# A change to a kernel

A Trainium2 kernel in raw Bass. Each change is traced through the code before it is run; then its result is given, and at the end why.

## The inputs

From the reference program:

~~~python
kernel_name = 'mk_flamingo_gated_d2_seqx_r8_19c38b'
~~~

The reference program's inputs, by name, type and shape:

~~~text
x: float32 [8, 128, 512]
ctx_4096: float32 [8, 128, 512]
mask_1x1xSxS2_ff0: float32 [1, 1, 128, 128]
g_xattn: float32 [2]
g_ffn: float32 [2]
L0_xattn_q_proj_w: float32 [4096, 512]
L0_xattn_k_proj_w: float32 [1024, 512]
L0_xattn_v_proj_w: float32 [1024, 512]
L0_xattn_o_proj_w: float32 [512, 4096]
L0_xattn_q_norm_w: float32 [128]
L0_xattn_k_norm_w: float32 [128]
L0_ffn_up: float32 [16, 32, 128]
L0_ffn_down: float32 [16, 128, 32]
L0_ffn_perm: int32 [512]
L1_xattn_Wt: float32 [128, 128]
L1_xattn_Wp: float32 [128, 128]
L1_xattn_Wg: float32 [128, 128]
L1_xattn_Wz: float32 [128, 16]
L1_xattn_gn_w: float32 [128]
L1_xattn_gn_b: float32 [128]
L1_ffn_gate_w: float32 [8, 512]
L1_ffn_gate_b: float32 [8]
L1_ffn_expert_w: float32 [8, 512, 512]
L1_ffn_expert_b: float32 [8, 512]
~~~

## The kernel

This version passes the check below. Parts that the changes do not touch are left out, as marked.

~~~python
from contextlib import ExitStack
import concourse.bass as bass
from concourse.bass import IndirectOffsetOnAxis
from concourse import mybir
F32 = mybir.dt.float32
F32R = mybir.dt.float32r
I32 = mybir.dt.int32
ALU = mybir.AluOpType
ACT = mybir.ActivationFunctionType
LN_EXP_SET = "natural_log_exp_and_others"
AX_X = mybir.AxisListType.X
P = 128
B = 8
HB = B // 2
D = 512
KT = D // P
T = B * P
HG = 4
G = 8
UNITS = G * B
# ... lines 21 to 27 stand in the diff
WARM2 = 2
SORTED = B + E - 1
def reached(eng, sem, value):
    if not (isinstance(value, int) and value <= 0):
        eng.wait_ge(sem, value)
def per_block(col, n):
    return col.unsqueeze(2).to_broadcast([P, col.shape[1], n])
def blocks(ap, k=HG):
    return ap.rearrange("p (k n) -> p k n", k=k)
def newton_rsqrt(eng, sem, count, half, seed, tmp, out, three_halves):
    eng.tensor_tensor(tmp, seed, seed, ALU.mult).then_inc(sem, 1)
    eng.wait_ge(sem, count + 1)
    eng.tensor_tensor(tmp, tmp, half, ALU.mult).then_inc(sem, 1)
    eng.wait_ge(sem, count + 2)
    eng.tensor_tensor(tmp, three_halves[:, 0:tmp.shape[1]], tmp, ALU.subtract).then_inc(sem, 1)
    eng.wait_ge(sem, count + 3)
    return eng.tensor_tensor(out, seed, tmp, ALU.mult)
def layernorm_stats(dve, s, b, step, count):
    dve.bn_stats(s.bn[:, b, :], s.x[:, b, :]).then_inc(step, 1)
    dve.wait_ge(step, count + 1)
    return dve.bn_aggr(s.mv[:, b, :], s.bn[:, b, :])
def updates_with_stats(dve, s, update, updated, bn_done, mv_done, xval_done):
    for i in range(B + 2):
        if i < B:
            update(i).then_inc(updated, 1)
        if 1 <= i <= B:
            dve.wait_ge(updated, i)
            dve.bn_stats(s.bn[:, i - 1, :], s.x[:, i - 1, :]).then_inc(bn_done, 1)
        if i >= 2:
            dve.wait_ge(bn_done, i - 1)
            dve.bn_aggr(s.mv[:, i - 2, :], s.bn[:, i - 2, :]).then_inc(mv_done, 1)
        if i in (HB + 1, B + 1):
            layernorm_half_var(dve, s, mv_done, i - 1, i // B).then_inc(xval_done, 1)
def negated_shift(dve, s, cols, rstd, shift):
    return dve.scalar_tensor_tensor(out=shift[:, cols], in0=s.mv[:, cols, 0], scalar=-1.0, in1=rstd[:, cols],
                                    op0=ALU.mult, op1=ALU.mult)
def layernorm_half_var(dve, s, step, count, c=None):
    cols = slice(0, B) if c is None else slice(c * HB, (c + 1) * HB)
    dve.wait_ge(step, count)
    return dve.tensor_scalar(s.xval[:, cols], s.mv[:, cols, 1], EPS, 0.5, ALU.add, ALU.mult)
class Mem:
    def __init__(self, nc, ctx):
        self.nc, self.ctx, self.sems = nc, ctx, []
    def sb(self, name, shape, dt=F32):
        return self.ctx.enter_context(self.nc.sbuf_tensor(name, shape, dt))
    def sem(self, name):
        self.sems.append(self.nc.alloc_semaphore(name))
        return self.sems[-1]
    def clear_sems(self):
        self.nc.clear_and_free_semaphores(self.sems)
        self.nc.all_engine_barrier()
def project_kv(nc, d, s):
    with ExitStack() as ctx:
# ... lines 81 to 85 left out
        xln = m.sb("xln1", [P, 2, D])
# ... lines 87 to 99 left out
        bn, mv = s.bn, s.mv
        xval = m.sb("xval1", [P, B])
        xseed = m.sb("xseed1", [P, B])
        xtmp = m.sb("xtmp1", [P, B])
        xrstd = m.sb("xrstd1", [P, B])
# ... lines 105 to 107 left out
        w_ld = [m.sem(f"kvw_ld{i}") for i in range(2)]
# ... lines 109 to 118 left out
        newton, rstd_done = m.sem("k_newton"), m.sem("k_rstd_done")
# ... lines 120 to 123 left out
        xval_done, xln_ln, xseed_done = m.sem("xval1_done"), m.sem("xln1_ln"), m.sem("xseed1_done")
        xrstd_done, xln_done = m.sem("xrstd1_done"), m.sem("xln1_done")
        xT_done, xT_hi_done, xT_lo_done = m.sem("xT1_done"), m.sem("xT1_hi_done"), m.sem("xT1_lo_done")
        kv_ps = s.ps[0:3]
        kT_ps = s.ps[3:5]
        xT_ps = s.ps[5:7]
# ... lines 130 to 132 left out
        stage = ExitStack()
        block = stage.enter_context(nc.Block())
# ... lines 135 to 214 left out
        def _(pool):
            pool.memset(s.c15[:, :], 1.5).then_inc(s.c15_set, 1)
            pool.wait_ge(s.c15_set, 1)
            for i in range(NK):
                pool.wait_ge(sumsq_done, i + 1)
                reached(pool, rstd_done, i)
                pool.tensor_scalar(val[:, i % 2, :], ss[:, i % 2, :], 0.5 / P, 0.5 * EPS, ALU.mult, ALU.add)\
                    .then_inc(newton, 1)
                pool.wait_ge(seed_done, i + 1)
                pool.wait_ge(newton, 4 * i + 1)
                reached(pool, k_scaled, i - 1)
                newton_rsqrt(pool, newton, 4 * i + 1, val[:, i % 2, :], seed[:, i % 2, :], tmp[:, i % 2, :],
                             rstd[:, i % 2, :], s.c15).then_inc(rstd_done, 1)
            pool.wait_ge(xseed_done, 1)
            newton_rsqrt(pool, newton, 4 * NK, xval[:, :], xseed[:, :], xtmp[:, :], xrstd[:, :], s.c15)\
                .then_inc(xrstd_done, 1)
# ... lines 231 to 336 left out
def attention(nc, d, s):
    with ExitStack() as ctx:
# ... lines 339 to 371 left out
        sum_scaled, x_done, x_step = m.sem("sum_scaled"), m.sem("x1_done"), m.sem("x1_step")
# ... lines 373 to 375 left out
        newton, rstd_done = m.sem("q_newton"), m.sem("q_rstd_done")
# ... lines 377 to 379 left out
        exp_done, rsum_done, p_done = m.sem("exp_done"), m.sem("rsum_done"), m.sem("p_done")
# ... lines 381 to 404 left out
        stage = ExitStack()
        block = stage.enter_context(nc.Block())
# ... lines 407 to 533 left out
        def _(dve):
# ... lines 535 to 554 left out
            def q_scale(u, b, g, odd):
                dve.wait_ge(rstd_done, u + 1)
                reached(dve, qT_done, u - 1)
                dve.tensor_tensor(blocks(q_sb[:, b % 2, :]), blocks(q_ps[b % 2][:, :]),
                                  per_block(rstd[:, b % 2, :], P), ALU.mult).then_inc(q_scaled, 1)
# ... lines 560 to 572 left out
            def x_stats(u, b, g, odd):
                if isinstance(g, int) and g == G - 1:
                    dve.wait_ge(x_done, b + 1)
# ... lines 576 to 580 left out
        def _(pe):
# ... lines 582 to 607 left out
            def p_transpose(u, b, g, odd):
                pe.wait_ge(p_done, u + 1)
# ... lines 610 to 630 left out
                pe.matmul(oT_ps[:, :], v_lo[:, b, :], pT_hi[:, :], start=False, stop=False)
                pe.matmul(oT_ps[:, :], v_hi[:, b, :], pT_lo[:, :], start=False, stop=True).then_inc(pv_done, 1)
# ... lines 633 to 731 stand in the diff
                for i in range(HG):
# ... lines 733 to 909 stand in the diff
            act.activation(yln[:, :], yval[:, :], ACT.Ln, scale=2.0).then_inc(yln_done, 1)
            act.wait_ge(yln_done, 1)
# ... lines 912 to 931 stand in the diff
                dve.wait_ge(y_done, b + 1)
# ... lines 933 to 978 stand in the diff
        m = Mem(nc, ctx)
        xln = s.g
        mv, xval, xseed = s.mv, s.xval, m.sb("xseed4", [P, B])
        xtmp, xrstd, xshift = m.sb("xtmp4", [P, B]), m.sb("xrstd4", [P, B]), m.sb("xshift4", [P, B])
# ... lines 983 to 1000 left out
        xT = [s.hid[:, c * KT:(c + 1) * KT, :] for c in range(2)]
# ... lines 1002 to 1009 left out
        bn_done, mv_done = m.sem("bn4_done"), m.sem("mv4_done")
        x3_done, xval_done, xshift_done = m.sem("x3_done"), m.sem("xval4_done"), m.sem("xshift4_done")
        ones_set = m.sem("ones_set")
        xln_ln, xseed_done, xrstd_done = m.sem("xln4_ln"), m.sem("xseed4_done"), m.sem("xrstd4_done")
        newton, xln_done = m.sem("newton4"), [m.sem(f"xln4_done{c}") for c in range(2)]
        xT_done, xT_copied = m.sem("xT4_done"), m.sem("xT4_copied")
        logit_done, gate_step, hot_done = m.sem("logit_done"), m.sem("gate_step"), m.sem("hot_done")
        hot_summed, rank_done, count_done = m.sem("hot_summed"), m.sem("rank_done"), m.sem("count_done")
        pos_done, tile_done, scattered = m.sem("pos_done"), m.sem("tile_done"), m.sem("scattered")
# ... lines 1019 to 1023 left out
        y_done, y_copied = m.sem("ey_done"), m.sem("ey_copied")
        y_stored = [m.sem(f"y_stored{i}") for i in range(2)]
        gathered, x_done, stored = [m.sem(f"gathered{b}") for b in range(B)], m.sem("x4_done"), m.sem("stored")
        xT_ps, logit_ps, rank_ps, hotT_ps = [s.ps[i] for i in (0, 1, 4, 5)], s.ps[2], s.ps[3], s.ps[4:6]
        gateT_ps, count_ps = s.ps[6:8], s.ps[0]
        bias_ps = s.ps[6:8]
        xsT_ps, y_ps = s.ps[0:2], s.ps[3:5]
# ... lines 1031 to 1047 left out
        stage = ExitStack()
        block = stage.enter_context(nc.Block())
        @block.sync
        def _(sp):
            sp.wait_ge(gate_w_set, 1)
            for dst, src in ((gate_w[:, :, 0:E], d.gate_w), (fold[:, :], d.fold), (gate_b[:, :], d.gate_b), (eid[:, :], d.eid),
                             (rows_before[:, :], d.rows_before), (upto[:, :, :], d.upto), (exp_b[:, :], d.exp_b)):
                sp.dma_start(dst, src).then_inc(small_ld, 16)
            sp.wait_ge(zero_set, 1)
            sp.dma_start(d.sorted_x.rearrange("t p n -> p t n"),
                         zero[:, :].unsqueeze(1).to_broadcast([P, SORTED, D])).then_inc(zero_stored, 16)
            sp.wait_ge(scattered, 16 * B)
            def load(t, slot, r):
                reached(sp, xsT_done, t - 1)
                sp.dma_start(xs[:, slot, :], d.sorted_x[t, :, :]).then_inc(xs_ld[slot], 16)
            def store(t, slot, r):
                sp.wait_ge(y_copied, t + 1)
                sp.dma_start(d.sorted_y[t, :, :], ys[:, slot, :]).then_inc(y_stored[slot], 16)
            run(sp, [(load, 2), (store, -1)])
            for b in range(B):
                sp.wait_ge(x_done, b + 1)
                sp.dma_start(d.out[:, b, :], s.x[:, b, :]).then_inc(stored, 16)
            sp.wait_ge(stored, 16 * B)
# ... lines 1071 to 1078 left out
            def normalise(b):
                act.activation(xln[:, b, :], s.x[:, b, :], ACT.Identity, bias=xshift[:, b:b + 1],
                               scale=xrstd[:, b:b + 1]).then_inc(xln_done[0], 1)
            def copy_xT(b):
                act.wait_ge(xT_done, b + 1)
                act.activation(xT[b // HB][:, :, (b % HB) * P:(b % HB + 1) * P], blocks(xT_ps[b % 4][:, :]), ACT.Copy)\
                    .then_inc(xT_copied, 1)
# ... lines 1086 to 1255 left out
        def _(pe):
# ... lines 1257 to 1259 left out
            def transpose_x(b):
                pe.wait_ge(xln_done[b // HB], b % HB + 1)
                reached(pe, xT_copied, b - 3)
                for kt in range(KT):
                    last = pe.transpose(xT_ps[b % 4][:, kt * P:(kt + 1) * P], xln[:, b, kt * P:(kt + 1) * P],
                                        s.ident[:, :])
                last.then_inc(xT_done, 1)
            def gates(c):
                pe.wait_ge(xT_copied, HB * (c + 1))
# ... lines 1269 to 1303 left out
            for b in range(B):
                pe.wait_ge(hotT_copied, b // HB + 1)
# ... lines 1306 to 1319 left out
            def multiply(t, slot, r):
# ... lines 1321 to 1323 left out
                for kt in range(KT):
                    pe.wait_ge(w_lo_done[kt // 2], 2 * t + kt % 2 + 1)
                    cols = slice(kt * P, (kt + 1) * P)
# ... lines 1327 to 1329 left out
                last.then_inc(y_done, 1)
# ... lines 1331 to 1334 left out
def flamingo(nc, a, out):
    d = Names()
    d.x = a["x"].rearrange("b t n -> t b n")
    d.ctx = a["ctx"].rearrange("b t n -> t b n")
    d.out = out.rearrange("b t n -> t b n")
    d.ctxT = a["ctxT"]
    d.kv_w = [a["kw_l"][0], a["kw_l"][1], a["vw_l"][0], a["vw_l"][1], a["wq_l"][0]]
# ... lines 1342 to 1348 stand in the diff
    d.gate_w, d.gate_b = a["gate_w_l"], a["gate_b"].to_broadcast([P, E])
    d.eid = a["iota"].to_broadcast([P, SORTED])
    d.fold = a["fold"]
# ... lines 1352 to 1360 stand in the diff
    d.sorted_y_rows = d.sorted_y.rearrange("t p n -> (t p) n")
    d.v_scr = nc.dram_tensor("v_scr", (G, P, B, P), F32, kind="Internal").ap()
    with ExitStack() as ctx:
        m = Mem(nc, ctx)
        s = Names()
        s.ps = [ctx.enter_context(nc.psum_tensor(f"bank{i}", [P, D], F32)) for i in range(8)]
        s.x = m.sb("x_sb", [P, B, D])
        s.xT_hi, s.xT_lo = m.sb("xT_hi", [P, KT, T], F32R), m.sb("xT_lo", [P, KT, T], F32R)
        s.ident = m.sb("ident_sb", [P, P])
        s.gates, s.tgates = m.sb("gates", [P, 4]), m.sb("tgates", [P, 4])
        s.eps, s.eps_set = m.sb("eps", [P, 1]), m.sem("eps_set")
        s.c15, s.c15_set = m.sb("three_halves", [P, B]), m.sem("three_halves_set")
        s.acc = m.sb("acc", [P, B, D])
        s.ctx_nat = m.sb("ctx_nat", [P, B, D])
        s.bn, s.mv, s.xval = m.sb("bn", [P, B, 6]), m.sb("mv", [P, B, 2]), m.sb("xval", [P, B])
# ... lines 1376 to 1384 left out
        s.z, s.g = s.acc, m.sb("g_sb", [P, B, D])
        s.group_mean, s.zmv = m.sb("group_mean", [P, P]), m.sb("zmv", [P, B, 2])
# ... lines 1387 to 1398 stand in the diff
    import concourse.bacc as bacc
    from concourse.bass_utils import run_bass_kernel_spmd
    i = {k: np.asarray(v) for k, v in inputs.items()}
    wz = i["L1_xattn_Wz"].reshape(8, 16, 16)
    wzT = np.zeros((P, P), np.float32)
    for g in range(8):
        wzT[16 * g:16 * g + 16, 16 * g:16 * g + 16] = wz[g].T
    arrays = {
# ... lines 1407 to 1409 left out
        "kw_l": i["L0_xattn_k_proj_w"].reshape(2, D, KT, P).transpose(0, 3, 2, 1),
        "vw_l": i["L0_xattn_v_proj_w"].reshape(2, D, KT, P).transpose(0, 3, 2, 1),
        "wq_l": i["L0_xattn_q_proj_w"].reshape(G, D, KT, P).transpose(0, 3, 2, 1),
        "wo_l": i["L0_xattn_o_proj_w"].reshape(D, G, HG, P).transpose(1, 3, 2, 0),
        "q_norm": i["L0_xattn_q_norm_w"].reshape(P, 1),
        "k_norm": i["L0_xattn_k_norm_w"].reshape(P, 1),
# ... lines 1416 to 1424 stand in the diff
        "wgT": i["L1_xattn_Wg"].T,
        "wpT": i["L1_xattn_Wp"].T,
        "gn_w": i["L1_xattn_gn_w"].reshape(P, 1),
        "gn_b": i["L1_xattn_gn_b"].reshape(P, 1),
        "gate_w_l": i["L1_ffn_gate_w"].reshape(E, KT, P).transpose(2, 1, 0),
        "gate_b": i["L1_ffn_gate_b"].reshape(1, E),
# ... lines 1431 to 1447 left out
~~~

## The check

Each version is built for the chip and then run in the instruction-level simulator with its race detector on. The run must end, and the outputs must be finite and agree with the reference within bounds. A version can fail by a data race, a semaphore race, a deadlock, NaN or inf, wrong values, a read of memory that it has not written, or a refusal by the build. The simulator fills memory that was never written with NaN and refuses most reads of bytes that still belong to an earlier tile.

## Change 1, to the kernel above

~~~diff
--- before.py
+++ after.py
@@ -21,7 +21,6 @@
 E = 8
 FH = 16
 FD = D // FH
-P3 = 3 * FD
 HALF = 512
 EPS = 1e-5
 WARM = 10
@@ -633,99 +632,119 @@
             run(pe, [(scores, 0), (q_proj, 2), (q_transpose, 1), (p_transpose, -1), (o_proj, -2), (values, -1)])
         stage.close()
         m.clear_sems()
-def feed_forward(nc, d, s):
+def middle(nc, d, s):
     with ExitStack() as ctx:
         m = Mem(nc, ctx)
-        xln = m.sb("xln2", [P, 2, D])
         mv, xval, xseed = s.mv, s.xval, m.sb("xseed2", [P, B])
         xtmp, xrstd, xshift = m.sb("xtmp2", [P, B]), m.sb("xrstd2", [P, B]), m.sb("xshift2", [P, B])
-        rows_i, rows_f = m.sb("rows_i", [P3, FH], I32), m.sb("rows_f", [P3, FH])
-        lo_rows, rows = m.sb("lo_rows", [P3, FH]), m.sb("rows", [P3, FH], I32)
         perm_col = m.sb("perm_col", [P, KT], I32)
-        up_space, up = m.sb("up_raw", [P, FH, P]), m.sb("up", [P3, FH, P], F32R)
-        up_raw = up_space[0:P3, :, :]
-        down = m.sb("down", [P, D])
-        xg = m.sb("xg", [P3, FH, T])
+        up, down = m.sb("up", [P, KT, P]), m.sb("down", [P, D])
         hid = s.hid
-        yT, yU = up_space[:, :, :].rearrange("p h m -> p (h m)").rearrange("p (i t) -> p i t", i=2), s.yU
+        xln2 = s.hid
+        plane = lambda e: s.exp_w[:, e:e + 2, :, :].rearrange("p e k n -> p (e k n)").rearrange("p (k t) -> p k t", k=KT)
+        xT = yU = plane(0)
+        xg = yT = plane(2)
         wt, wzT, wgT, mT = m.sb("wt", [P, P]), m.sb("wzT", [P, P]), m.sb("wgT", [P, P]), m.sb("mT", [P, P])
         zbn = m.sb("zbn", [P, B, 6])
         dev = m.sb("dev", [P, B])
         gn_w, gn_b = m.sb("gn_w", [P, 1]), m.sb("gn_b", [P, 1])
-        col_ld, col_step = m.sem("col_ld"), m.sem("col_step")
-        rows_ld, up_ld, down_ld, w_ld = m.sem("rows_ld"), m.sem("up_ld"), m.sem("down_ld"), m.sem("l1w_ld")
-        rows_step, rows_done = m.sem("rows_step"), m.sem("rows_done")
+        xln = m.sb("xln3", [P, HB, D])
+        prod = m.sb("prod", [P, 2, D])
+        row, att, yval = m.sb("att_row", [P, B]), m.sb("att", [P, B]), m.sb("yval", [P, B])
+        yln, yseed, ytmp, yrstd = (m.sb(n, [P, B]) for n in ("yln", "yseed", "ytmp", "yrstd"))
+        l1w_ld, perm_ld, up_ld = m.sem("l1w_ld"), m.sem("perm_ld"), m.sem("updown_ld")
+        wg_ld, col_ld, wp_ld = m.sem("wg_ld"), m.sem("col_ld"), m.sem("wp_ld")
         xln_ln, xseed_done, xrstd_done = m.sem("xln2_ln"), m.sem("xseed2_done"), m.sem("xrstd2_done")
         newton, xshift_done = m.sem("newton2"), m.sem("xshift2_done")
         xln_done = [m.sem(f"xln2_done{i}") for i in range(2)]
-        xT_done, xT_hi_done, xT_lo_done = m.sem("xT2_done"), m.sem("xT2_hi_done"), m.sem("xT2_lo_done")
-        xT_stored = m.sem("xT2_stored")
-        gathered = [m.sem(f"head_gathered{h}") for h in range(FH)]
-        up_hi_done, up_lo_done = m.sem("up_hi_done"), m.sem("up_lo_done")
+        xT_done, xT_copied = m.sem("xT2_done"), [m.sem(f"xT2_copied{i}") for i in range(2)]
+        xT_stored = [m.sem(f"xT2_stored{c}") for c in range(2)]
+        gathered = [m.sem(f"xg_gathered{n}") for n in range(2 * KT)]
         up_done, gelu_done, down_done = m.sem("up_done"), m.sem("gelu_done"), m.sem("down_done")
         yT_copied = m.sem("yT_copied")
-        scattered = [m.sem(f"yT_scattered{jt}") for jt in range(KT)]
+        scattered = [m.sem(f"yT_scattered{c}") for c in range(2)]
+        yU_ld = [m.sem(f"yU_ld{c}") for c in range(2)]
         mT_done, mT_copied = m.sem("mT_done"), m.sem("mT_copied")
-        z_done, z_copied, g_done, g_copied = m.sem("z_done"), m.sem("z_copied"), m.sem("g_done"), m.sem("g_copied")
-        zstat_step, gmean_done = m.sem("zstat_step"), m.sem("gmean_done")
-        dev_step, gvar_done = m.sem("dev_step"), m.sem("gvar_done")
-        xT_ps, z_ps, up_ps, yT_ps = [s.ps[i] for i in (0, 1, 4, 5)], s.ps[6:8], s.ps[2:6], s.ps[6:8]
-        g_ps = s.ps[4:6]
-        mT_ps, sm_ps = s.ps[2], s.ps[0]
+        z_done, z_copied = m.sem("z_done"), [m.sem(f"z_copied{i}") for i in range(2)]
+        g_done, g_copied = m.sem("g_done"), m.sem("g_copied")
+        zbn_done, zmv_done, gmean_done = m.sem("zbn_done"), m.sem("zmv_done"), m.sem("gmean_done")
+        dev_step, gvar_done, gvar_copied = m.sem("dev_step"), m.sem("gvar_done"), m.sem("gvar_copied")
+        col_step = m.sem("col_step")
+        y_done, x_done, xval_done = m.sem("y_done"), m.sem("x2_done"), m.sem("xval3_done")
+        bn_done, mv_done = m.sem("bn3_done"), m.sem("mv3_done")
+        xln3_ln, xseed3_done, xrstd3_done = m.sem("xln3_ln"), m.sem("xseed3_done"), m.sem("xrstd3_done")
+        newton3, xshift3_done, xln3_done = m.sem("newton3"), m.sem("xshift3_done"), m.sem("xln3_done")
+        p_done, row_done, att_done = m.sem("pp_done"), m.sem("row_done"), m.sem("att_done")
+        att_step, yval_done = m.sem("att_step"), m.sem("yval_done")
+        yln_done, yseed_done, yrstd_done = m.sem("yln_done"), m.sem("yseed_done"), m.sem("yrstd_done")
+        res_done, ctx_scaled, centred = m.sem("res_done"), m.sem("ctx_scaled"), m.sem("centred")
+        xT_ps, z_ps, mT_ps = [s.ps[i] for i in (0, 1, 4, 5)], s.ps[6:8], s.ps[2]
+        up_ps, yT_ps, g_ps, sm_ps = s.ps[2:6], s.ps[0:2], s.ps[6], s.ps[7]
+        y_ps, p_ps = [s.ps[i] for i in (6, 0, 1)], s.ps[2:6]
         PACKS = 2 * KT
+        ZD = (0, 1, 2, 4, 6)
+        ZA = (3, 5, 7)
+        def z_copied_to(eng, b):
+            eng.wait_ge(z_copied[0] if b in ZD else z_copied[1], (ZD if b in ZD else ZA).index(b) + 1)
         stage = ExitStack()
         block = stage.enter_context(nc.Block())
         @block.sync
         def _(sp):
-            for dst, src in ((wt, d.wt), (wzT, d.wzT), (wgT, d.wgT), (s.group_mean, d.group_mean)):
-                sp.dma_start(dst[:, :], src).then_inc(w_ld, 16)
-            for dst, src in ((gn_w, d.gn_w), (gn_b, d.gn_b), (s.wpT, d.wpT)):
-                sp.dma_start(dst[:, :], src).then_inc(col_ld if dst is not s.wpT else s.wp_ld, 16)
-            for part in range(3):
-                sp.dma_start(rows_i[part * FD:(part + 1) * FD, :], d.perm_heads).then_inc(rows_ld, 16)
-            sp.dma_start(perm_col[:, :], d.perm_col).then_inc(rows_ld, 16)
-            for part in range(3):
-                sp.dma_start(up_raw[part * FD:(part + 1) * FD, :, :], d.up).then_inc(up_ld, 16)
-            sp.dma_start(down[:, :], d.down).then_inc(down_ld, 16)
-            for b in range(0, B, 2):
-                tok = slice(b * P, (b + 2) * P)
-                for part, (xT, done) in enumerate(((s.xT_hi, xT_hi_done), (s.xT_lo, xT_lo_done))):
-                    sp.wait_ge(done, b + 2)
-                    sp.dma_start(d.xT_scr[part, :, :, tok].rearrange("k p n -> p k n"),
-                                 xT[:, :, tok].bitcast(F32)).then_inc(xT_stored, 16)
-            for jt in range(KT):
-                sp.wait_ge(scattered[jt], 16)
+            for dst, src in ((wt, d.wt), (wzT, d.wzT)):
+                sp.dma_start(dst[:, :], src).then_inc(l1w_ld, 16)
+            sp.dma_start(perm_col[:, :], d.perm_col).then_inc(perm_ld, 16)
+            sp.dma_start(up[:, :, :], d.up).then_inc(up_ld, 16)
+            sp.dma_start(down[:, :], d.down).then_inc(up_ld, 16)
+            for dst, src in ((wgT, d.wgT), (s.group_mean, d.group_mean)):
+                sp.dma_start(dst[:, :], src).then_inc(wg_ld, 16)
+            for dst, src in ((gn_w, d.gn_w), (gn_b, d.gn_b)):
+                sp.dma_start(dst[:, :], src).then_inc(col_ld, 16)
+            sp.dma_start(s.wpT[:, :], d.wpT).then_inc(wp_ld, 16)
             for c in range(2):
-                half = slice(c * HALF, (c + 1) * HALF)
-                sp.dma_start(yU[:, :, half], d.yT_scr[:, half].rearrange("(k p) n -> p k n", p=P))\
-                    .then_inc(s.yU_ld[c], 16)
+                for pair in range(2):
+                    for i in range(2):
+                        sp.wait_ge(xT_copied[i], 2 * c + pair + 1)
+                    tok = slice(c * HALF + pair * 2 * P, c * HALF + (pair + 1) * 2 * P)
+                    sp.dma_start(d.xT_scr[c][:, pair * 2 * P:(pair + 1) * 2 * P].rearrange("(k p) n -> p k n", p=P),
+                                 xT[:, :, tok]).then_inc(xT_stored[c], 16)
+            for c in range(2):
+                sp.wait_ge(scattered[c], 16 * KT)
+                sp.dma_start(yU[:, :, c * HALF:(c + 1) * HALF], d.yT_scr[c].rearrange("(k p) n -> p k n", p=P))\
+                    .then_inc(yU_ld[c], 16)
+                for e in (4 + 2 * c, 5 + 2 * c):
+                    sp.dma_start(s.exp_w[:, e, :, :], d.exp_w[e]).then_inc(s.exp_ld, 16)
+            for e in (2, 3):
+                sp.dma_start(s.exp_w[:, e, :, :], d.exp_w[e]).then_inc(s.exp_ld, 16)
+            sp.wait_ge(y_done, B)
+            for e in (0, 1):
+                sp.dma_start(s.exp_w[:, e, :, :], d.exp_w[e]).then_inc(s.exp_ld, 16)
         @block.scalar
         def _(act):
             act.activation(xtmp[:, :], xval[:, :], ACT.Ln, scale=2.0).then_inc(xln_ln, 1)
             act.wait_ge(xln_ln, 1)
             act.activation(xseed[:, :], xtmp[:, :], ACT.Exp, scale=-0.5).then_inc(xseed_done, 1)
-            def normalise(b):
-                act.wait_ge(xshift_done, 1)
-                reached(act, xT_done, b - 1)
-                act.activation(xln[:, b % 2, :], s.x[:, b, :], ACT.Identity, bias=xshift[:, b:b + 1],
-                               scale=xrstd[:, b:b + 1]).then_inc(xln_done[1], 1)
             def copy_z(b):
                 act.wait_ge(z_done, b + 1)
-                act.activation(s.z[:, b, :], z_ps[b % 2][:, :], ACT.Copy).then_inc(z_copied, 1)
-            normalise(1)
-            for b in range(B):
-                if b % 2 and b + 2 < B:
-                    normalise(b + 2)
+                act.activation(s.z[:, b, :], z_ps[b % 2][:, :], ACT.Copy).then_inc(z_copied[1], 1)
+            def normalise2(b):
+                act.activation(xln2[:, b, :], s.x[:, b, :], ACT.Identity, bias=xshift[:, b:b + 1],
+                               scale=xrstd[:, b:b + 1]).then_inc(xln_done[1], 1)
+            def copy_xT(b):
                 act.wait_ge(xT_done, b + 1)
-                act.activation(s.xT_hi[:, :, b * P:(b + 1) * P], blocks(xT_ps[b % 4][:, :]), ACT.Copy)\
-                    .then_inc(xT_hi_done, 1)
-                if b == HB:
-                    act.wait_ge(mT_done, 1)
-                    act.activation(mT[:, :], mT_ps[:, 0:P], ACT.Copy).then_inc(mT_copied, 1)
-            act.wait_ge(up_ld, 16 * 3)
-            act.activation(up[:, :, :], up_raw[:, :, :], ACT.Copy).then_inc(up_hi_done, 1)
-            for b in range(B):
-                copy_z(b)
+                act.activation(xT[:, :, b * P:(b + 1) * P], blocks(xT_ps[b % 4][:, :]), ACT.Copy)\
+                    .then_inc(xT_copied[1], 1)
+            act.wait_ge(xshift_done, 1)
+            normalise2(1)
+            normalise2(3)
+            copy_xT(1)
+            copy_z(3)
+            normalise2(5)
+            copy_xT(3)
+            normalise2(7)
+            copy_xT(5)
+            copy_z(5)
+            copy_xT(7)
+            copy_z(7)
             act.preload_act_table(ACT.Gelu)
             for n in range(PACKS):
                 reached(act, down_done, n - 1)
@@ -733,177 +752,23 @@
                     act.wait_ge(up_done, HG * n + i + 1)
                     act.activation(hid[:, HG * (n % 2) + i, :], up_ps[i][:, :], ACT.Gelu).then_inc(gelu_done, 1)
             act.preload_act_table_set(LN_EXP_SET)
-            for b in range(B):
-                act.wait_ge(g_done, b + 1)
-                act.activation(s.g[:, b, :], g_ps[b % 2][:, :], ACT.Copy).then_inc(g_copied, 1)
-        @block.gpsimd
-        def _(pool):
-            pool.wait_ge(xseed_done, 1)
-            newton_rsqrt(pool, newton, 0, xval[:, :], xseed[:, :], xtmp[:, :], xrstd[:, :], s.c15)\
-                .then_inc(xrstd_done, 1)
-            pool.wait_ge(rows_done, 1)
-            pool.wait_ge(xT_stored, 16 * B)
-            for h in range(FH):
-                pool.indirect_dma_start(out=xg[:, h, :], out_offset=None, in_=d.xT_scr_rows,
-                                        in_offset=IndirectOffsetOnAxis(ap=rows[:, h:h + 1], axis=0))\
-                    .then_inc(gathered[h], 16)
-            for jt in range(KT):
-                pool.wait_ge(yT_copied, 2 * jt + 2)
-                pool.indirect_dma_start(out=d.yT_scr,
-                                        out_offset=IndirectOffsetOnAxis(ap=perm_col[:, jt:jt + 1], axis=0),
-                                        in_=yT[:, jt % 2, :], in_offset=None).then_inc(scattered[jt], 16)
-        @block.vector
-        def _(dve):
-            def gather_rows():
-                dve.memset(lo_rows[:, :], 0.0).then_inc(rows_step, 1)
-                dve.wait_ge(rows_step, 1)
-                dve.memset(lo_rows[2 * FD:P3, :], float(D)).then_inc(rows_step, 1)
-                dve.wait_ge(rows_ld, 16 * 4)
-                dve.tensor_copy(rows_f[:, :], rows_i[:, :]).then_inc(rows_step, 1)
-                dve.wait_ge(rows_step, 3)
-                dve.tensor_tensor(rows_f[:, :], rows_f[:, :], lo_rows[:, :], ALU.add).then_inc(rows_step, 1)
-                dve.wait_ge(rows_step, 4)
-                dve.tensor_copy(rows[:, :], rows_f[:, :]).then_inc(rows_done, 1)
-            def normalise(b):
-                dve.wait_ge(xrstd_done, 1)
-                reached(dve, xT_done, b - 1)
-                dve.tensor_scalar(xln[:, b % 2, :], s.x[:, b, :], mv[:, b, 0:1], xrstd[:, b:b + 1],
-                                  ALU.subtract, ALU.mult).then_inc(xln_done[0], 1)
-            dve.wait_ge(xrstd_done, 1)
-            negated_shift(dve, s, slice(0, B), xrstd, xshift).then_inc(xshift_done, 1)
-            normalise(0)
-            for b in range(B):
-                if b == HB:
-                    gather_rows()
-                if b % 2 == 0 and b + 2 < B:
-                    normalise(b + 2)
-                dve.wait_ge(xT_hi_done, b + 1)
-                dve.tensor_tensor(s.xT_lo[:, :, b * P:(b + 1) * P], blocks(xT_ps[b % 4][:, :]),
-                                  s.xT_hi[:, :, b * P:(b + 1) * P].bitcast(F32), ALU.subtract)\
-                    .then_inc(xT_lo_done, 1)
-            dve.wait_ge(up_hi_done, 1)
-            dve.tensor_tensor(up[FD:2 * FD, :, :], up_raw[FD:2 * FD, :, :], up[FD:2 * FD, :, :].bitcast(F32),
-                              ALU.subtract).then_inc(up_lo_done, 1)
-            for b in range(B):
-                dve.wait_ge(z_copied, b + 1)
-                dve.bn_stats(zbn[:, b, :], s.z[:, b, :]).then_inc(zstat_step, 1)
-                dve.wait_ge(zstat_step, 2 * b + 1)
-                dve.bn_aggr(s.zmv[:, b, :], zbn[:, b, :]).then_inc(zstat_step, 1)
-            dve.wait_ge(gmean_done, 1)
-            dve.tensor_copy(s.gmean[:, :], sm_ps[:, 0:B]).then_inc(dev_step, 1)
-            dve.wait_ge(dev_step, 1)
-            dve.tensor_tensor(dev[:, :], s.zmv[:, :, 0], s.gmean[:, :], ALU.subtract).then_inc(dev_step, 1)
-            dve.wait_ge(dev_step, 2)
-            dve.tensor_tensor(dev[:, :], dev[:, :], dev[:, :], ALU.mult).then_inc(dev_step, 1)
-            dve.wait_ge(dev_step, 3)
-            dve.tensor_tensor(dev[:, :], dev[:, :], s.zmv[:, :, 1], ALU.add).then_inc(dev_step, 1)
-            for n in range(PACKS):
-                jt, c = divmod(n, 2)
-                dve.wait_ge(down_done, n + 1)
-                if jt >= 2:
-                    dve.wait_ge(scattered[jt - 2], 16)
-                dve.tensor_copy(yT[:, jt % 2, c * HALF:(c + 1) * HALF], yT_ps[n % 2][:, :])\
-                    .then_inc(yT_copied, 1)
-                if n == PACKS // 2:
-                    dve.wait_ge(gvar_done, 1)
-                    dve.tensor_copy(s.gvar[:, :], sm_ps[:, 256:256 + B]).then_inc(dev_step, 1)
-            dve.wait_ge(col_ld, 32)
-            dve.tensor_tensor(s.tw[:, :], gn_w[:, :], s.tgates[:, 1:2], ALU.mult).then_inc(col_step, 1)
-            dve.tensor_tensor(s.tb[:, :], gn_b[:, :], s.tgates[:, 1:2], ALU.mult).then_inc(col_step, 1)
-            dve.tensor_scalar(s.nmean[:, :], s.gmean[:, :], -1.0, None, ALU.mult).then_inc(col_step, 1)
-        @block.tensor
-        def _(pe):
-            def z_product(b):
-                reached(pe, z_copied, b - 1)
-                pe.matmul(z_ps[b % 2][:, :], mT[:, :], s.ctx_nat[:, b, :], start=True, stop=True).then_inc(z_done, 1)
-            for b in range(B):
-                pe.wait_ge(xln_done[b % 2], b // 2 + 1)
-                reached(pe, xT_lo_done, b - 3)
-                for kt in range(KT):
-                    last = pe.transpose(xT_ps[b % 4][:, kt * P:(kt + 1) * P], xln[:, b % 2, kt * P:(kt + 1) * P],
-                                        s.ident[:, :])
-                last.then_inc(xT_done, 1)
-                if b == HB:
-                    pe.wait_ge(w_ld, 16 * 4)
-                    pe.matmul(mT_ps[:, 0:P], wt[:, :], wzT[:, :], start=True, stop=True).then_inc(mT_done, 1)
-            pe.wait_ge(mT_copied, 1)
-            for b in range(B):
-                z_product(b)
-            pe.wait_ge(up_lo_done, 1)
-            pe.wait_ge(down_ld, 16)
-            for n in range(PACKS + 1):
-                if n < PACKS:
-                    jt, c = divmod(n, 2)
-                    for i in range(HG):
-                        pe.wait_ge(gathered[HG * jt + i], 16)
-                        reached(pe, gelu_done, HG * (n - 1) + i + 1)
-                        pe.matmul(up_ps[i][:, :], up[:, HG * jt + i, :],
-                                  xg[:, HG * jt + i, c * HALF:(c + 1) * HALF].bitcast(F32R), start=True, stop=True)\
-                            .then_inc(up_done, 1)
-                if n == 1:
-                    pe.wait_ge(z_copied, B)
-                if n >= 1:
-                    k = n - 1
-                    pe.wait_ge(gelu_done, HG * (k + 1))
-                    reached(pe, yT_copied, k - 1)
-                    for i in range(HG):
-                        hh = HG * (k // 2) + i
-                        last = pe.matmul(yT_ps[k % 2][FD * i:FD * (i + 1), :], down[:, hh * FD:(hh + 1) * FD],
-                                         hid[:, HG * (k % 2) + i, :], start=True, stop=True)
-                    last.then_inc(down_done, 1)
-                if n == 2:
-                    pe.wait_ge(zstat_step, 2 * B)
-                    pe.wait_ge(xT_lo_done, B)
-                    pe.matmul(sm_ps[:, 0:B], s.group_mean[:, :], s.zmv[:, :, 0], start=True, stop=True)\
-                        .then_inc(gmean_done, 1)
-                if n == 3:
-                    pe.wait_ge(dev_step, 4)
-                    pe.matmul(sm_ps[:, 256:256 + B], s.group_mean[:, :], dev[:, :], start=True, stop=True)\
-                        .then_inc(gvar_done, 1)
-            for b in range(B):
-                reached(pe, g_copied, b - 1)
-                pe.matmul(g_ps[b % 2][:, :], wgT[:, :], s.ctx_nat[:, b, :], start=True, stop=True).then_inc(g_done, 1)
-        stage.close()
-def nonlocal_attention(nc, d, s):
-    with ExitStack() as ctx:
-        m = Mem(nc, ctx)
-        xln = m.sb("xln3", [P, HB, D])
-        mv, xval, xseed = s.mv, s.xval, m.sb("xseed3", [P, B])
-        xtmp, xrstd, xshift = m.sb("xtmp3", [P, B]), m.sb("xrstd3", [P, B]), m.sb("xshift3", [P, B])
-        prod = m.sb("prod", [P, 2, D])
-        row, att, yval = m.sb("att_row", [P, B]), m.sb("att", [P, B]), m.sb("yval", [P, B])
-        yln, yseed, ytmp, yrstd = (m.sb(n, [P, B]) for n in ("yln", "yseed", "ytmp", "yrstd"))
-        y_done, x_done, xval_done = m.sem("y_done"), m.sem("x2_done"), m.sem("xval3_done")
-        bn_done, mv_done = m.sem("bn3_done"), m.sem("mv3_done")
-        xln_ln, xseed_done, xrstd_done = m.sem("xln3_ln"), m.sem("xseed3_done"), m.sem("xrstd3_done")
-        newton, xshift_done, xln_done = m.sem("newton3"), m.sem("xshift3_done"), m.sem("xln3_done")
-        p_done, row_done, att_done = m.sem("pp_done"), m.sem("row_done"), m.sem("att_done")
-        att_step, yval_done = m.sem("att_step"), m.sem("yval_done")
-        yln_done, yseed_done, yrstd_done = m.sem("yln_done"), m.sem("yseed_done"), m.sem("yrstd_done")
-        res_done, ctx_scaled, centred = m.sem("res_done"), m.sem("ctx_scaled"), m.sem("centred")
-        y_ps, p_ps, att_ps = s.ps[0:3], s.ps[3:7], s.ps[7]
-        stage = ExitStack()
-        block = stage.enter_context(nc.Block())
-        @block.sync
-        def _(sp):
-            for e in range(E):
-                sp.dma_start(s.exp_w[:, e, :, :], d.exp_w[e]).then_inc(s.exp_ld, 16)
-        @block.scalar
-        def _(act):
+            act.wait_ge(g_done, B)
+            act.wait_ge(col_step, 2)
             for b in range(B):
                 act.activation(s.ctx_nat[:, b, :], s.ctx_nat[:, b, :], ACT.Identity, bias=s.tb[:, 0:1],
                                scale=s.tgates[:, 1:2]).then_inc(ctx_scaled, 1)
             for c in range(2):
                 cols = slice(c * HB, (c + 1) * HB)
                 act.wait_ge(xval_done, c + 1)
-                act.activation(xtmp[:, cols], xval[:, cols], ACT.Ln, scale=2.0).then_inc(xln_ln, 1)
-                act.wait_ge(xln_ln, c + 1)
-                act.activation(xseed[:, cols], xtmp[:, cols], ACT.Exp, scale=-0.5).then_inc(xseed_done, 1)
-                act.wait_ge(xshift_done, c + 1)
+                act.activation(xtmp[:, cols], xval[:, cols], ACT.Ln, scale=2.0).then_inc(xln3_ln, 1)
+                act.wait_ge(xln3_ln, c + 1)
+                act.activation(xseed[:, cols], xtmp[:, cols], ACT.Exp, scale=-0.5).then_inc(xseed3_done, 1)
+                act.wait_ge(xshift3_done, c + 1)
                 for b in range(c * HB, (c + 1) * HB):
                     reached(act, p_done, b - HB + 1)
                     act.activation(xln[:, b % HB, :], s.x[:, b, :], ACT.Identity, bias=xshift[:, b:b + 1],
-                                   scale=xrstd[:, b:b + 1]).then_inc(xln_done, 1)
+                                   scale=xrstd[:, b:b + 1]).then_inc(xln3_done, 1)
+            act.wait_ge(col_step, 3)
             for b in range(B):
                 act.activation(s.z[:, b, :], s.z[:, b, :], ACT.Identity, bias=s.nmean[:, b:b + 1]).then_inc(centred, 1)
             act.wait_ge(yval_done, 1)
@@ -912,20 +777,92 @@
             act.activation(yseed[:, :], yln[:, :], ACT.Exp, scale=-0.5).then_inc(yseed_done, 1)
         @block.gpsimd
         def _(pool):
+            pool.wait_ge(xseed_done, 1)
+            newton_rsqrt(pool, newton, 0, xval[:, :], xseed[:, :], xtmp[:, :], xrstd[:, :], s.c15)\
+                .then_inc(xrstd_done, 1)
+            pool.wait_ge(perm_ld, 16)
+            for c in range(2):
+                pool.wait_ge(xT_stored[c], 32)
+                for jt in range(KT):
+                    pool.indirect_dma_start(out=xg[:, jt, c * HALF:(c + 1) * HALF], out_offset=None, in_=d.xT_scr[c],
+                                            in_offset=IndirectOffsetOnAxis(ap=perm_col[:, jt:jt + 1], axis=0))\
+                        .then_inc(gathered[c * KT + jt], 16)
+            for n in range(PACKS):
+                c, jt = divmod(n, KT)
+                pool.wait_ge(yT_copied, n + 1)
+                pool.indirect_dma_start(out=d.yT_scr[c],
+                                        out_offset=IndirectOffsetOnAxis(ap=perm_col[:, jt:jt + 1], axis=0),
+                                        in_=yT[:, jt, c * HALF:(c + 1) * HALF], in_offset=None).then_inc(scattered[c], 16)
             for c in range(2):
                 cols = slice(c * HB, (c + 1) * HB)
-                pool.wait_ge(xseed_done, c + 1)
-                newton_rsqrt(pool, newton, 3 * c, xval[:, cols], xseed[:, cols], xtmp[:, cols], xrstd[:, cols],
-                             s.c15).then_inc(xrstd_done, 1)
+                pool.wait_ge(xseed3_done, c + 1)
+                newton_rsqrt(pool, newton3, 3 * c, xval[:, cols], xseed[:, cols], xtmp[:, cols], xrstd[:, cols],
+                             s.c15).then_inc(xrstd3_done, 1)
                 if c == 0:
                     pool.wait_ge(ctx_scaled, B)
                 for b in (range(2), range(2, B))[c]:
-                    pool.wait_ge(xln_done, b + 1)
+                    pool.wait_ge(xln3_done, b + 1)
                     pool.tensor_tensor(s.x[:, b, :], s.x[:, b, :], s.ctx_nat[:, b, :], ALU.add).then_inc(res_done, 1)
             pool.wait_ge(yseed_done, 1)
-            newton_rsqrt(pool, newton, 6, yval[:, :], yseed[:, :], ytmp[:, :], yrstd[:, :], s.c15).then_inc(yrstd_done, 1)
+            newton_rsqrt(pool, newton3, 6, yval[:, :], yseed[:, :], ytmp[:, :], yrstd[:, :], s.c15).then_inc(yrstd_done, 1)
         @block.vector
         def _(dve):
+            def copy_z(b):
+                dve.wait_ge(z_done, b + 1)
+                dve.tensor_copy(s.z[:, b, :], z_ps[b % 2][:, :]).then_inc(z_copied[0], 1)
+            def normalise2(b):
+                dve.tensor_scalar(xln2[:, b, :], s.x[:, b, :], mv[:, b, 0:1], xrstd[:, b:b + 1],
+                                  ALU.subtract, ALU.mult).then_inc(xln_done[0], 1)
+            def copy_xT(b):
+                dve.wait_ge(xT_done, b + 1)
+                dve.tensor_copy(xT[:, :, b * P:(b + 1) * P], blocks(xT_ps[b % 4][:, :])).then_inc(xT_copied[0], 1)
+            def z_stats(b):
+                z_copied_to(dve, b)
+                dve.bn_stats(zbn[:, b, :], s.z[:, b, :]).then_inc(zbn_done, 1)
+                dve.wait_ge(zbn_done, b + 1)
+                dve.bn_aggr(s.zmv[:, b, :], zbn[:, b, :]).then_inc(zmv_done, 1)
+            dve.wait_ge(mT_done, 1)
+            dve.tensor_copy(mT[:, :], mT_ps[:, 0:P]).then_inc(mT_copied, 1)
+            for b in (0, 1, 2):
+                copy_z(b)
+            dve.wait_ge(xrstd_done, 1)
+            negated_shift(dve, s, slice(0, B), xrstd, xshift).then_inc(xshift_done, 1)
+            normalise2(0)
+            normalise2(2)
+            copy_xT(0)
+            normalise2(4)
+            copy_xT(2)
+            normalise2(6)
+            copy_z(4)
+            copy_xT(4)
+            copy_z(6)
+            copy_xT(6)
+            for b in range(B):
+                z_stats(b)
+            for n in range(PACKS):
+                c, jt = divmod(n, KT)
+                dve.wait_ge(down_done, n + 1)
+                dve.tensor_copy(yT[:, jt, c * HALF:(c + 1) * HALF], yT_ps[n % 2][:, :]).then_inc(yT_copied, 1)
+                dve.wait_ge(g_done, n + 1)
+                dve.tensor_copy(s.g[:, n, :], g_ps[:, :]).then_inc(g_copied, 1)
+                if n == 2:
+                    dve.wait_ge(gmean_done, 1)
+                    dve.tensor_copy(s.gmean[:, :], sm_ps[:, 0:B]).then_inc(dev_step, 1)
+                    dve.wait_ge(zmv_done, B)
+                    dve.wait_ge(dev_step, 1)
+                    dve.tensor_tensor(dev[:, :], s.zmv[:, :, 0], s.gmean[:, :], ALU.subtract).then_inc(dev_step, 1)
+                    dve.wait_ge(dev_step, 2)
+                    dve.tensor_tensor(dev[:, :], dev[:, :], dev[:, :], ALU.mult).then_inc(dev_step, 1)
+                    dve.wait_ge(dev_step, 3)
+                    dve.tensor_tensor(dev[:, :], dev[:, :], s.zmv[:, :, 1], ALU.add).then_inc(dev_step, 1)
+                if n == 3:
+                    dve.wait_ge(col_ld, 32)
+                    dve.tensor_tensor(s.tw[:, :], gn_w[:, :], s.tgates[:, 1:2], ALU.mult).then_inc(col_step, 1)
+                    dve.tensor_tensor(s.tb[:, :], gn_b[:, :], s.tgates[:, 1:2], ALU.mult).then_inc(col_step, 1)
+                    dve.tensor_scalar(s.nmean[:, :], s.gmean[:, :], -1.0, None, ALU.mult).then_inc(col_step, 1)
+                if n == 5:
+                    dve.wait_ge(gvar_done, 1)
+                    dve.tensor_copy(s.gvar[:, :], sm_ps[:, 256:256 + B]).then_inc(gvar_copied, 1)
             def update_x(b):
                 if b == HB + 3:
                     shift(0)
@@ -933,46 +870,110 @@
                 return dve.scalar_tensor_tensor(out=s.x[:, b, :], in0=y_ps[b % 3][:, :], scalar=s.tgates[:, 2:3],
                                                 in1=s.x[:, b, :], op0=ALU.mult, op1=ALU.add)
             def shift(c):
-                dve.wait_ge(xrstd_done, c + 1)
-                negated_shift(dve, s, slice(c * HB, (c + 1) * HB), xrstd, xshift).then_inc(xshift_done, 1)
+                dve.wait_ge(xrstd3_done, c + 1)
+                negated_shift(dve, s, slice(c * HB, (c + 1) * HB), xrstd, xshift).then_inc(xshift3_done, 1)
             updates_with_stats(dve, s, update_x, x_done, bn_done, mv_done, xval_done)
             for b in range(B):
                 if b == 1:
                     shift(1)
                 dve.wait_ge(p_done, b + 1)
                 reached(dve, row_done, b - 1)
+                if b == 0:
+                    dve.wait_ge(g_copied, B)
                 dve.tensor_tensor_reduce(out=prod[:, b % 2, :], in0=p_ps[b % 4][:, :], in1=s.g[:, b, :],
                                          scale=1.0, scalar=0.0, op0=ALU.mult, op1=ALU.add,
                                          accum_out=row[:, b:b + 1]).then_inc(row_done, 1)
             dve.wait_ge(att_done, 1)
-            dve.tensor_scalar(att[:, :], att_ps[:, 0:B], 16.0, None, ALU.mult).then_inc(att_step, 1)
+            dve.tensor_scalar(att[:, :], sm_ps[:, 128:128 + B], 16.0, None, ALU.mult).then_inc(att_step, 1)
             dve.wait_ge(att_step, 1)
             dve.tensor_tensor(yval[:, :], att[:, :], att[:, :], ALU.mult).then_inc(att_step, 1)
             dve.wait_ge(att_step, 2)
+            dve.wait_ge(gvar_copied, 1)
             dve.tensor_tensor(yval[:, :], yval[:, :], s.gvar[:, :], ALU.mult).then_inc(att_step, 1)
             dve.wait_ge(att_step, 3)
             dve.tensor_scalar(yval[:, :], yval[:, :], EPS, 0.5, ALU.add, ALU.mult).then_inc(yval_done, 1)
+            dve.wait_ge(col_step, 1)
             dve.tensor_scalar(att[:, :], att[:, :], s.tw[:, 0:1], None, ALU.mult).then_inc(att_step, 1)
             dve.wait_ge(yrstd_done, 1)
             dve.wait_ge(att_step, 4)
             dve.tensor_tensor(s.a_col[:, :], att[:, :], yrstd[:, :], ALU.mult).then_inc(att_step, 1)
         @block.tensor
         def _(pe):
+            def z_product(b):
+                if b >= 2:
+                    z_copied_to(pe, b - 2)
+                pe.matmul(z_ps[b % 2][:, :], mT[:, :], s.ctx_nat[:, b, :], start=True, stop=True).then_inc(z_done, 1)
+            def transpose_x(b):
+                pe.wait_ge(xln_done[b % 2], b // 2 + 1)
+                if b >= 4:
+                    pe.wait_ge(xT_copied[b % 2], (b - 4) // 2 + 1)
+                for kt in range(KT):
+                    last = pe.transpose(xT_ps[b % 4][:, kt * P:(kt + 1) * P], xln2[:, b, kt * P:(kt + 1) * P],
+                                        s.ident[:, :])
+                last.then_inc(xT_done, 1)
+            pe.wait_ge(l1w_ld, 32)
+            pe.matmul(mT_ps[:, 0:P], wt[:, :], wzT[:, :], start=True, stop=True).then_inc(mT_done, 1)
+            pe.wait_ge(mT_copied, 1)
+            for b in range(4):
+                z_product(b)
+            for b in range(4):
+                transpose_x(b)
+            for b in range(4, B):
+                z_product(b)
+                transpose_x(b)
+            pe.wait_ge(up_ld, 32)
+            pe.wait_ge(wg_ld, 32)
+            for i in range(2):
+                pe.wait_ge(xT_copied[i], HB)
+            for i in (6, 7):
+                z_copied_to(pe, i)
+            for n in range(PACKS + 1):
+                if n < PACKS:
+                    c, jt = divmod(n, KT)
+                    pe.wait_ge(gathered[n], 16)
+                    for i in range(HG):
+                        reached(pe, gelu_done, HG * (n - 1) + i + 1)
+                        rows = slice(FD * i, FD * (i + 1))
+                        pe.matmul(up_ps[i][:, :], up[rows, jt, :], xg[rows, jt, c * HALF:(c + 1) * HALF],
+                                  start=True, stop=True).then_inc(up_done, 1)
+                if n >= 1:
+                    k = n - 1
+                    kt = k % KT
+                    pe.wait_ge(gelu_done, HG * (k + 1))
+                    reached(pe, yT_copied, k - 1)
+                    for i in range(HG):
+                        hh = HG * kt + i
+                        last = pe.matmul(yT_ps[k % 2][FD * i:FD * (i + 1), :], down[:, hh * FD:(hh + 1) * FD],
+                                         hid[:, HG * (k % 2) + i, :], start=True, stop=True)
+                    last.then_inc(down_done, 1)
+                if n < PACKS:
+                    reached(pe, g_copied, n)
+                    pe.matmul(g_ps[:, :], wgT[:, :], s.ctx_nat[:, n, :], start=True, stop=True).then_inc(g_done, 1)
+                if n == 1:
+                    pe.wait_ge(zmv_done, B)
+                    pe.matmul(sm_ps[:, 0:B], s.group_mean[:, :], s.zmv[:, :, 0], start=True, stop=True)\
+                        .then_inc(gmean_done, 1)
+                if n == 4:
+                    pe.wait_ge(dev_step, 4)
+                    pe.matmul(sm_ps[:, 256:256 + B], s.group_mean[:, :], dev[:, :], start=True, stop=True)\
+                        .then_inc(gvar_done, 1)
+            pe.wait_ge(g_copied, B)
+            pe.wait_ge(yT_copied, PACKS)
             for b in range(B):
-                pe.wait_ge(s.yU_ld[b // HB], 16)
+                pe.wait_ge(yU_ld[b // HB], 16)
                 reached(pe, x_done, b - 2)
                 for kt in range(KT):
                     last = pe.transpose(y_ps[b % 3][:, kt * P:(kt + 1) * P],
-                                        s.yU[:, kt, b * P:(b + 1) * P], s.ident[:, :])
+                                        yU[:, kt, b * P:(b + 1) * P], s.ident[:, :])
                 last.then_inc(y_done, 1)
-            pe.wait_ge(s.wp_ld, 16)
+            pe.wait_ge(wp_ld, 16)
             for b in range(B):
-                pe.wait_ge(xln_done, b + 1)
+                pe.wait_ge(xln3_done, b + 1)
                 reached(pe, row_done, b - 3)
                 pe.matmul(p_ps[b % 4][:, :], s.wpT[:, :], xln[:, b % HB, :], start=True, stop=True)\
                     .then_inc(p_done, 1)
             pe.wait_ge(row_done, B)
-            pe.matmul(att_ps[:, 0:B], s.group_mean[:, :], row[:, :], start=True, stop=True).then_inc(att_done, 1)
+            pe.matmul(sm_ps[:, 128:128 + B], s.group_mean[:, :], row[:, :], start=True, stop=True).then_inc(att_done, 1)
         stage.close()
 def experts(nc, d, s):
     with ExitStack() as ctx:
@@ -1342,7 +1343,7 @@
     d.ident, d.qw, d.kw, d.mask = a["ident"], a["q_norm"], a["k_norm"], a["mask"]
     d.g_xattn, d.g_ffn = a["g_xattn"].to_broadcast([P, 2]), a["g_ffn"].to_broadcast([P, 2])
     d.wq, d.wo = a["wq_l"], a["wo_l"]
-    d.perm_heads, d.perm_col = a["perm_heads"], a["perm_col"]
+    d.perm_col = a["perm_col"]
     d.up, d.down = a["up_l"], a["down_l"]
     d.wt, d.wzT, d.wgT, d.wpT = a["wt"], a["wzT"], a["wgT"], a["wpT"]
     d.group_mean, d.gn_w, d.gn_b = a["group_mean"], a["gn_w"], a["gn_b"]
@@ -1352,9 +1353,8 @@
     d.rows_before, d.upto = a["rows_before"], a["upto"].to_broadcast([P, E, E])
     d.exp_b, d.exp_w = a["exp_b"], a["exp_w_l"]
     d.kT_scr = nc.dram_tensor("kT_scr", (G, P, T), F32, kind="Internal").ap()
-    d.xT_scr = nc.dram_tensor("xT_scr", (2, KT, P, T), F32, kind="Internal").ap()
-    d.xT_scr_rows = d.xT_scr.rearrange("a k p n -> (a k p) n")
-    d.yT_scr = nc.dram_tensor("yT_scr", (D, T), F32, kind="Internal").ap()
+    d.xT_scr = [nc.dram_tensor(f"xT_scr{c}", (D, HALF), F32, kind="Internal").ap() for c in range(2)]
+    d.yT_scr = [nc.dram_tensor(f"yT_scr{c}", (D, HALF), F32, kind="Internal").ap() for c in range(2)]
     d.sorted_x = nc.dram_tensor("sorted_x", (SORTED, P, D), F32, kind="Internal").ap()
     d.sorted_y = nc.dram_tensor("sorted_y", (SORTED, P, D), F32, kind="Internal").ap()
     d.sorted_x_rows = d.sorted_x.rearrange("t p n -> (t p) n")
@@ -1387,12 +1387,9 @@
         s.gmean, s.gvar = m.sb("gmean", [P, B]), m.sb("gvar", [P, B])
         s.tw, s.a_col, s.wpT = m.sb("tw", [P, 1]), m.sb("a_col", [P, B]), m.sb("wpT", [P, P])
         s.hid = m.sb("hid", [P, 2 * HG, HALF])
-        s.yU = s.hid[:, :, :].rearrange("p i t -> p (i t)").rearrange("p (k t) -> p k t", k=KT)
-        s.yU_ld = [m.sem(f"yU_ld{c}") for c in range(2)]
-        s.tb, s.nmean, s.wp_ld = m.sb("tb", [P, 1]), m.sb("nmean", [P, B]), m.sem("wp_ld")
-        feed_forward(nc, d, s)
+        s.tb, s.nmean = m.sb("tb", [P, 1]), m.sb("nmean", [P, B])
         s.exp_w, s.exp_ld = m.sb("exp_w", [P, E, KT, D]), m.sem("exp_ld")
-        nonlocal_attention(nc, d, s)
+        middle(nc, d, s)
         experts(nc, d, s)
 def kernel(**inputs):
     import numpy as np
@@ -1416,9 +1413,8 @@
         "mask": i["mask_1x1xSxS2_ff0"].reshape(P, P),
         "g_xattn": i["g_xattn"].reshape(1, 2),
         "g_ffn": i["g_ffn"].reshape(1, 2),
-        "perm_heads": i["L0_ffn_perm"].reshape(FH, FD).T,
         "perm_col": i["L0_ffn_perm"].reshape(KT, P).T,
-        "up_l": i["L0_ffn_up"].transpose(1, 0, 2),
+        "up_l": i["L0_ffn_up"].reshape(KT, HG, FD, P).transpose(1, 2, 0, 3).reshape(P, KT, P),
         "down_l": i["L0_ffn_down"].transpose(1, 0, 2).reshape(P, D),
         "wt": i["L1_xattn_Wt"],
         "wzT": wzT,
~~~

### Trace

1. The diff in order.
- Constants: `P3` goes.
- `middle` replaces `feed_forward` and `nonlocal_attention`. `xln2` is `s.hid`; `xT`/`yU` are `plane(0)` (`exp_w` slots 0,1); `xg`/`yT` are `plane(2)` (slots 2,3).
- Banks: xT 0,1,4,5; z 6,7; mT 2; up 2..5; yT 0,1; g 6; sm 7; y 6,0,1; p 2..5.
- Sync: new load semaphores, xT stores per half, yU loads, expert loads in order 4,5,6,7,2,3,0,1.
- Scalar and vector: z copies split by `ZD`/`ZA`, xT copies split by parity; g is copied inside the pack loop.
- Pool: 8 gathers, 8 scatters, then the residual work.
- Tensor: z, transposes, packs, y, p and att in one block.
- Setup: `xT_scr` and `yT_scr` become two DRAM tensors each, `up_l` is relaid, `s.exp_w` is allocated earlier, `s.yU` and `s.wp_ld` go.

2. Space. The old first stage held xln 4 KiB, up_raw 8, up 8, down 2, xg 64 and four weights 2: 88 KiB. The new one holds exp_w 64, xln3 8, prod 4, up 2, down 2 and weights 2: 82 KiB, over the same persistent buffers. The large terms fall by 6 KiB and the added `[P, B]` columns are tens of bytes each. It fits.

3. Can the first phase deadlock? PE order: mT, z0..z3, T0..T3, z4, T4, z5, T5, z6, T6, z7, T7. DVE: mT copy, z0, z1, z2, shift, n0, n2, cT0, n4, cT2, n6, z4, cT4, z6, cT6. ACT: n1, n3, cT1, z3, n5, cT3, n7, cT5, z5, cT7, z7.
z2 needs z0 copied (`z_copied[0]` >= 1), and z3 needs z1 (2). z4 needs z2 (3), all before DVE's shift. T4 needs n4, which follows cT0, and `xT_copied[0]` >= 1. z5 needs `z_copied[1]` >= 1: ACT's z3 waits for z_done 4, behind cT1, and T1 is already issued. z6 needs DVE's z4 copy, behind cT2, and T2 is already issued. T6 needs n6 and `xT_copied[0]` >= 2, both before it. z7 needs ACT's z5 copy behind cT5, with T5 issued. T7 needs n7 and cT3. The last copies wait for z7 and T7. No cycle.

4. Bank reuse there. `z_copied_to(b - 2)` gives the last reader of bank 6 or 7. For b=7 in `transpose_x`, bank 5 was last read by cT3, and `(7-4)//2+1` = 2 on the odd semaphore is exactly cT3. Before the packs PE waits for both `xT_copied` at 4, and for z 6 (count 5) and z 7 (count 3). So banks 0,1,4,5,6,7 are free, and bank 2 was freed by `mT_copied`.

5. Store and gather. Slots 0,1 hold 2*4*512 = 4096 words, viewed as 4x1024. For c=1, pair=0, SP waits for 3 on both parities, so blocks 0..5 are copied, and stores columns 512..767. Each `xT_stored[c]` ends at 32, which Pool waits for in full. The gather takes `perm[jt*128+p]` into partition p. Head 4*jt+i is therefore at partitions 32i..32i+31. `up_l` reshaped to (KT,HG,FD,P) and transposed (1,2,0,3) puts head 4*jt+i at those same rows. `gathered[c*KT+jt]` is index n of PE's `divmod(n, KT)`. The values agree.

6. Is the K=32 matmul legal at row 96? `up[rows, jt, :]` and `xg[rows, ...]` are both fp32 and start at 32i. The Trainium skill's TensorE page allows row starts 0/32/64/96. Its PSUM page warns against different row tiles writing one bank together; here row tile i always writes `up_ps[i]`, a bank of its own. Dropping F32R for fp32 is plain precision gain. What the builder derives for row 96 is not printed; column start 96 of `yT_ps` was already used.

7. Pack loop. At n=0 PE does up 0 and g 0. At n=1 it does up 1, down 0, then `g_copied >= 1`. DVE's first trip waits down_done 1, issued by then, copies yT, then g 0. At n=4, g waits for 4, down 3 having been issued; the gvar matmul waits for dev_step 4, all made in DVE's n=2 trip, which needs down_done 3, g_done 3 and gmean_done from PE's n=1. The PE tail n=8 does down 7 only. DVE's n=5 gvar wait is met by PE n=4. gmean waits zmv_done 8, made before DVE's loop from z copies that are complete. No cycle.
ACT at n overwrites `hid` slot n%2 after `down_done >= n-1`, which covers pack n-2. `xln2` lies in the same buffer, but every transpose was copied before up 0.

8. Is `yT` over `xg` a race? The DVE write of [jt, half c] waits down_done n+1, which waited gelu n, which waited up n, the reader of that same region. Gathers for other packs target other regions. Scatter n waits yT_copied n+1 and lands in `yT_scr[c]`; its rows come from a permutation, so they are unique. `scattered[c]` >= 64 is the full sum of four DMAs, as the DMA page requires.

9. Is `yU` over `xT`, or an expert load, too early? The yU half c load waits scattered[c], which descends from gathered and from xT_stored[c] = 32, the reader of that half. Slots 4..7 alias nothing. Slots 2,3 load after both scattered counts, hence after every yT read and every up matmul. Slots 0,1 wait `y_done` 8, the last yU transposes. `exp_ld` still totals 128; the expert phase's wait on it is left out.

10. Shared layernorm columns. `xtmp`, `xseed` and `xval` were last used by Pool's first Newton. ACT's second Ln waits xval_done from DVE, which had waited xrstd_done. The last xrstd/xshift reads were normalise2(6) and (7), observed by PE through xln_done before the y transposes. `newton3` bases 0, 3, 6 match three increments each.

11. Later stage. The y transposes wait g_copied 8 and yT_copied 8, freeing banks 6,0,1; `x_done >= b-2` covers bank b%3. The p banks 2..5 were last read by gelu, awaited at 32. The att matmul in bank 7 waits row_done 8, later on in-order DVE than the gmean and gvar copies, so no bank conflict. ACT overwrites ctx_nat after g_done 8, the last PE read, and uses `tb` after col_step 2 and `nmean` after 3; the DVE increments come in that order. `prod` waits g_copied 8, `yval` waits gvar_copied. DVE's shift(0) needs ACT and Pool progress from xval_done 1, given at trip 5 before update 7.

12. Removed names: `P3`, `perm_heads`, `s.yU`, `s.wp_ld`, `xT_scr_rows` have no printed use left. Waits per gathered head fall from 16 semaphores to 8.

13. No fault found. The riskiest access is the expert-weight region serving as xT, yU, xg and yT; `sp.wait_ge(scattered[c], 16 * KT)` and `sp.wait_ge(y_done, B)` close it. The residue of doubt is the fp32 row tile at 96 and the unseen expert phase. The forecast is a pass.

Verdict before the run: it passes the check (chance of passing: 77 in 100).

### Result

The version passed the check. It also gave the right result on a Trainium2 chip.

## Why change 1 passed

A near version failed with a semaphore race:

~~~text
SemaphoreRace: Pool (I-6184) increments semaphore 123:xg_gathered0 from 16 to 32 and is not ordered after PE (I-6537)'s wait for it >= 16, which can be met by Pool (I-6171) (incremented it to 16) and also by this update: on hardware the wait may pass after either.
~~~

From that version to this one:

~~~diff
--- before.py
+++ after.py
@@ -660,5 +660,5 @@
         xT_done, xT_copied = m.sem("xT2_done"), [m.sem(f"xT2_copied{i}") for i in range(2)]
         xT_stored = [m.sem(f"xT2_stored{c}") for c in range(2)]
-        gathered = [m.sem(f"xg_gathered{jt}") for jt in range(KT)]
+        gathered = [m.sem(f"xg_gathered{n}") for n in range(2 * KT)]
         up_done, gelu_done, down_done = m.sem("up_done"), m.sem("gelu_done"), m.sem("down_done")
         yT_copied = m.sem("yT_copied")
@@ -787,5 +787,5 @@
                     pool.indirect_dma_start(out=xg[:, jt, c * HALF:(c + 1) * HALF], out_offset=None, in_=d.xT_scr[c],
                                             in_offset=IndirectOffsetOnAxis(ap=perm_col[:, jt:jt + 1], axis=0))\
-                        .then_inc(gathered[jt], 16)
+                        .then_inc(gathered[c * KT + jt], 16)
             for n in range(PACKS):
                 c, jt = divmod(n, KT)
@@ -931,5 +931,5 @@
                 if n < PACKS:
                     c, jt = divmod(n, KT)
-                    pe.wait_ge(gathered[jt], 16 * (c + 1))
+                    pe.wait_ge(gathered[n], 16)
                     for i in range(HG):
                         reached(pe, gelu_done, HG * (n - 1) + i + 1)
~~~

The easiest place to break was the gather hand-over. Pool issues four gathers for c=0 and four for c=1. The second set waits only for `pool.wait_ge(xT_stored[c], 32)`, and nothing makes it wait for PE to consume the first set.

The near version gave both halves of one jt the semaphore `gathered[jt]` and had PE wait `16 * (c + 1)`. For `xg_gathered0`, the c=0 gather takes it to 16 and the c=1 gather takes it from 16 to 32. The message names exactly that: Pool (I-6184) is not ordered after PE (I-6537)'s wait for 16, which I-6171 or I-6184 can meet. The Trainium skill's DMA page gives the reason: two in-flight DMAs sharing a semaphore can fill each other's count, since up to 16 engines finish independently.

Here `.then_inc(gathered[c * KT + jt], 16)` and `pe.wait_ge(gathered[n], 16)` give each of the eight gathers its own semaphore, and n equals c*KT+jt, so one DMA alone can meet each wait. `scattered[c]` is shared by four scatters, but its only wait asks for the full 64. The rule comes from the message and the DMA page.

The trace in hindsight. The forecast was right. Step 5 decided the gather by matching `gathered[c*KT+jt]` to PE's n, but it only checked that the indices agree. It did not ask whether another DMA could meet the same wait, which is the risk the near version shows. Step 8 did close `scattered[c]`, with 64 as the full sum. For `exp_ld`, step 9 gives only the total of 128, since the wait on it is not printed.
Recounted: 88 and 82 KiB, z counts 5 and 3, gelu 32, xT waits of 3.
The result settles the doubt of step 6 over fp32 row tiles starting at 96: it builds, and the chip gave the right result. The left-out expert phase, whose wait on `exp_ld` step 9 could not see and which step 13 kept as a doubt, also passes with the new load order.

To carry over. When a gather is split into halves that can be in flight together, check that each partial wait has a semaphore that only its own DMA increments; share one only where the wait asks for the full sum, or where each increment that the wait does not count is ordered after the wait or after the increments that it counts.
